# A change to a kernel

A Trainium2 kernel in raw Bass. Each change is traced through the code before it is run; then its result is given, and at the end why.

## The inputs

From the reference program:

~~~python
kernel_name = 'mk_conv_preact_d2_conv_nchw768_9aa759'
~~~

The reference program's inputs, by name, type and shape:

~~~text
x: float32 [2, 768, 64, 64]
L0_conv_in_proj_w: float32 [1536, 768]
L0_conv_conv_w: float32 [1536, 1, 3, 3]
L0_conv_conv_b: float32 [1536]
L0_conv_x_proj_w: float32 [56, 1536]
L0_conv_dt_w: float32 [1, 1536, 48]
L0_conv_dt_b: float32 [1, 1536]
L0_conv_A_log: float32 [1, 1536, 4]
L0_conv_D_param: float32 [1, 1536]
L0_conv_ln_g: float32 [1536]
L0_conv_ln_b: float32 [1536]
L0_conv_out_proj_w: float32 [768, 1536]
L1_conv_w1: float32 [2, 32, 24, 96]
L1_conv_b1: float32 [2, 32, 96]
L1_conv_w2: float32 [2, 32, 96, 24]
L1_conv_b2: float32 [2, 32, 24]
~~~

## The kernel

This version passes the check below. Parts that the changes do not touch are left out, as marked.

~~~python
from contextlib import ExitStack
import numpy as np
import concourse.bass as bass
from concourse import mybir
F32 = mybir.dt.float32
ALU = mybir.AluOpType
ACT = mybir.ActivationFunctionType
AX = mybir.AxisListType
P = 128
NB, C, H, W = 2, 768, 64, 64
L = H * W
DI = 2 * C
NS = 4
RANK = C // 16
KT = C // P
DT = DI // P
NP = DT // 2
ROWS = 4
T = ROWS * W
NCH = H // ROWS
TT = T // P
# ... lines 22 to 32 left out
SHARED = NP - 2
TAPS = [(1, 1), (0, 1), (2, 1), (1, 0), (1, 2), (0, 0), (0, 2), (2, 0), (2, 2)]
PE_TAPS = {SHARED: TAPS[:4], PE_PAIR: TAPS}
# ... lines 36 to 42 left out
def setup_stage(nc, d, k):
    with ExitStack() as ctx:
# ... lines 45 to 50 left out
        group = sb("setup_group", [P, KT, C])
        stats = sb("setup_stats", [P, L // 512, 6])
        agg = sb("setup_agg", [P, KT, NB, 2])
        moments = sb("setup_moments", [P, KT, NB, 2])
# ... lines 55 to 60 left out
        gmean = sb("setup_gmean", [P, KT * NB])
        gvar = sb("setup_gvar", [P, KT * NB])
        gsq = sb("setup_gsq", [P, KT * NB])
# ... lines 64 to 80 left out
        tiles = [(b, t) for b in range(NB) for t in range(KT)]
# ... lines 82 to 119 left out
        def _(dve):
# ... lines 121 to 139 left out
            dve.memset(k.one[:, :], 1.0)
# ... lines 141 to 157 left out
            link(dve.tensor_tensor(moments[:, :, :, 1], moments[:, :, :, 1], var, ALU.add))
# ... lines 159 to 168 left out
            both = ps_group[:, 0:KT * NB * 2].rearrange("p (t b m) -> p (t b) m", b=NB, m=2)
# ... lines 170 to 172 left out
            dve.tensor_scalar(gvar[:, :], gvar[:, :], 0.0, GN_EPS, ALU.max, ALU.add).then_inc(var_ok, 1)
# ... lines 174 to 180 left out
        def _(pe):
# ... lines 182 to 192 left out
            for c in range(KT):
                near = range(max(c - 1, 0), min(c + 2, KT))
# ... lines 195 to 198 left out
class Chunk:
    def __init__(self, c, b=None, i=None, odd=None):
# ... lines 201 to 204 left out
        fixed = isinstance(c, int)
        self.fixed = fixed
        self.there = not fixed or 1 <= c <= NB * NCH
        self.first = fixed and self.there and self.i == 0
        self.last = fixed and self.there and self.i == NCH - 1
        self.rows = ROWS - 1 if self.last else ROWS
    def __add__(self, n):
        if self.fixed:
# ... lines 213 to 224 left out
def scan_stage(nc, d, k):
    with ExitStack() as ctx:
# ... lines 227 to 238 left out
        xn = sb("xn", [P, KT, T])
        x0 = sb("x0", [P, KT, W])
# ... lines 241 to 251 left out
        xt = sb("xt", [P, TT, C])
        side = sb("side", [P, TT, C])
        row0 = sb("row0", [P, DT, W])
        ln = sb("ln", [P, 4, TT])
        ps_o = pb("ps_o", [P, TT, 2, 512])
        ps_i = pb("ps_i", [P, 512])
        ps_d = pb("ps_d", [P, 512])
        ps_x = pb("ps_x", [P, 512])
        ps_y = pb("ps_y", [P, 512])
# ... lines 261 to 265 left out
        conv_done, conv_taken = sem("conv_done"), sem("conv_taken")
        xp_done, xd_ready, bc_out, bc_in = sem("xp_done"), sem("xd_ready"), sem("bc_out"), [sem("b_in"), sem("c_in")]
# ... lines 268 to 272 left out
        ln_step, var_ready, log_ready, rstd_ready = sem("ln_step"), sem("var_ready"), sem("log_ready"), sem("rstd_ready")
        xb_ready, z_ready, zsq_ready, zst_done, zst_kept = sem("xb_ready"), sem("z_ready"), sem("zsq_ready"), sem("zst_done"), sem("zst_kept")
# ... lines 275 to 277 left out
        per_chunk = [
# ... lines 279 to 281 left out
            (y_ready, NP), (y_used, NP), (ysq_ready, NP), (tap_done, TAPPED), (conv_done, 2), (skip_ready, NP), (conv_taken, 1), (bc_out, 16), (bc_in[0], 16), (bc_in[1], 16),
            (z_ready, TT), (zsq_ready, TT), (zst_done, TT), (f1_done, TT), (f1_ready, TT),
            (ln_step, 3), (var_ready, 1), (log_ready, 1), (rstd_ready, 1), (zst_kept, 1),
            (x_normed, 1), (xp_done, 1), (xd_ready, 1), (xb_ready, 1),
# ... lines 286 to 289 left out
        xt_chunks = d.x_tok.rearrange("(g t p) c -> g p t c", t=TT, p=P)
        x2_chunks = d.x2.rearrange("(g t p) c -> g p t c", t=TT, p=P)
        z1_chunks = d.z1.rearrange("b q (i t h) c -> b i h q t c", t=TT, h=2)
        END = Chunk(NB * NCH)
        @block.sync
        def _(sp):
            def load_x(ch):
                if ch.c > 1 if ch.fixed else True:
# ... lines 298 to 302 left out
            def spread_bc(ch):
                sp.wait_ge(xd_ready, ch.c + 1)
                sp.sem_inc(turn, 1)
                for part in bc_in:
                    sp.wait_ge(part, 16 * ch.c)
                    sp.sem_inc(turn, 1)
                sp.dma_start(d.bc.rearrange("o (n t) -> (o n) t", t=T), k.xd[RANK:XR, :]).then_inc(bc_out, 16)
                sp.wait_ge(bc_out, 16 * (ch.c + 1))
                sp.sem_inc(turn, 1)
                for m, used in enumerate((dbu_ready, yc_done)):
                    sp.wait_ge(used, NP * ch.c)
                    sp.sem_inc(turn, 1)
                    sp.dma_start(bc[:, m, :, :].rearrange("p n t -> p (n t)"),
                                 d.bc[:, m * NS * T:(m + 1) * NS * T].to_broadcast([P, NS * T])).then_inc(bc_in[m], 16)
            def store(ch):
                sp.wait_ge(z_ready, TT * ch.c + TT)
                sp.sem_inc(turn, 1)
                sp.dma_start(x2_chunks[ch.c - 1], xt[:, :, :]).then_inc(x2_out, 16)
                sp.wait_ge(f1_ready, TT * ch.c + TT)
                sp.sem_inc(turn, 1)
                for h in range(2):
                    sp.dma_start(z1_chunks[ch.b, ch.i, h], side[h * W:(h + 1) * W, :, :]).then_inc(z1_out, 16)
            def body(ch):
                if (ch + 3).first:
                    sp.wait_ge(in0_done, NP)
                    load_x0((ch + 3).b)
                if (ch + -1).there:
                    store(ch + -1)
                sp.wait_ge(x2_out, 16 * ch.c)
                sp.sem_inc(turn, 1)
                sp.wait_ge(zsq_ready, TT * ch.c)
                sp.sem_inc(turn, 1)
                sp.wait_ge(f1_done, TT * ch.c)
                sp.sem_inc(turn, 1)
                sp.dma_start(xt[:, :, :], xt_chunks[ch.c - 1]).then_inc(xt_in, 16)
                if (ch + 1).there:
                    spread_bc(ch + 1)
                if (ch + 3).there:
                    load_x(ch + 3)
            load_x0(0)
            for c in range(1, 3):
                load_x(Chunk(c))
            spread_bc(Chunk(1))
            load_x(Chunk(3))
            chunk_loop(sp, body)
            store(END)
            sp.wait_ge(x2_out, 16 * (END.c + 1))
            sp.wait_ge(z1_out, 32 * (END.c + 1))
        @block.tensor
        def _(pe):
            def in_proj(ch, p):
                pe.wait_ge(xs_ready, NP * ch.c + p)
                if p == 0:
                    pe.wait_ge(x_normed, ch.c + 1)
                n = ch.rows * W
                for j in range(2):
                    m = (2 * p + j) * P
                    for t in range(KT):
                        last = pe.matmul(ps_i[:, j * T:j * T + n], k.w_in[:, t, m:m + P], xn[:, t, 0:n],
                                         start=(t == 0), stop=(t == KT - 1))
                last.then_inc(in_done, 1)
            def first_row(b, part):
                n = ROW_PARTS.index((b, part))
                pe.wait_ge(x0_normed, b + 1)
                if part.start:
                    pe.wait_ge(row0_ready, n)
                for j, m in enumerate(part):
                    for t in range(KT):
                        last = pe.matmul(ps_x[:, j * W:(j + 1) * W], k.w_in[:, t, m * P:(m + 1) * P], x0[:, t, :],
                                         start=(t == 0), stop=(t == KT - 1))
                last.then_inc(in0_done, 1)
            def convolve(ch, p):
                if p == SHARED:
                    pe.wait_ge(xd_ready, ch.c)
                    if ch.fixed and ch.c == 1:
                        pe.wait_ge(row0_ready, NP)
                else:
                    pe.wait_ge(centre_done, PE_PAIR * ch.c + PE_PAIR)
                pe.wait_ge(xs_ready, NP * ch.c + p + 1)
                if ch.first:
                    pe.wait_ge(xs_zero, 2 * NP * ch.b + p + 1)
                if ch.last:
                    pe.wait_ge(xs_zero, 2 * NP * ch.b + NP + p + 1)
                for j in range(2):
                    out = ps_x[:, j * T:(j + 1) * T].rearrange("p (r w) -> p r w", w=W)
                    for dy, dx in PE_TAPS[p]:
                        a, e = max(0, 1 - dx), W - max(0, dx - 1)
                        last = pe.matmul(out[:, :, a:e], k.conv_diag[:, DIAGS.index((p, j, (dy, dx))), :],
                                         xs[:, 2 * p + j, dy:dy + ROWS, a + dx - 1:e + dx - 1],
                                         start=((dy, dx) == TAPS[0]), stop=((dy, dx) == PE_TAPS[p][-1]), skip_group_check=True)
                last.then_inc(conv_done, 1)
# ... lines 394 to 401 stand in the diff
                for j in range(2):
                    t = 2 * p + j
                    last = pe.matmul(ps_x[0:XR, 0:T], k.w_x[:, t, :], u[:, ch.odd, t, :], start=(t == 0), stop=(t == DT - 1))
                if p == NP - 1:
                    last.then_inc(xp_done, 1)
            def step(ch, p):
                if p == 0:
                    pe.wait_ge(xd_ready, ch.c + 1)
                pe.wait_ge(delta_ready, NP * ch.c + p)
                for j in range(2):
                    m = (2 * p + j) * P
                    last = pe.matmul(ps_d[:, j * T:(j + 1) * T], k.w_dt[0:ONE + 1, m:m + P],
                                     k.xd[0:ONE + 1, :], start=True, stop=True)
                last.then_inc(dt_done, 1)
            def out_proj(ch, p, beside=None):
                pe.wait_ge(y_ready, NP * ch.c + p + 1)
# ... lines 418 to 423 stand in the diff
                    for tt in range(TT):
                        cut = slice(tt * P, (tt + 1) * P)
                        lhs = y[:, p % RING, j, cut]
                        pe.matmul(ps_o[:, tt, 0, 0:CH2 + 1], lhs, k.w_out[:, t, 0:CH2 + 1],
                                  start=(t == 0), stop=(t == DT - 1))
                        if beside is not None:
                            result_sums(beside, 2 * j + tt)
                        pe.matmul(ps_o[:, tt, 1, 0:CH2], lhs, k.w_out[:, t, CH2 + 1:C + 1],
                                  start=(t == 0), stop=(t == DT - 1))
                        last = pe.matmul(ps_y[:, tt:tt + 1], ysq[:, p % 2, j, cut], k.one[:, :],
                                         start=(t == 0 and tt == 0), stop=(t == DT - 1), skip_group_check=True)
                last.then_inc(y_used, 1)
            def transform(ch, tt):
                pe.wait_ge(z_ready, TT * ch.c + tt + 1)
                for j in range(2):
# ... lines 439 to 456 stand in the diff
                prev, nxt, far = ch + -1, ch + 1, ch + 2
                def project(p):
                    if far.there:
                        in_proj(far, p)
                if nxt.there:
                    convolve(nxt, SHARED)
                if prev.there:
                    out_proj(prev, NP - 1)
                step(ch, 2)
                project(0)
                project(1)
                step(ch, 3)
                if nxt.there:
                    convolve(nxt, PE_PAIR)
                if prev.there:
                    for tt in range(TT):
                        transform(prev, tt)
                project(2)
                step(ch, 4)
                out_proj(ch, 0)
                project(3)
# ... lines 478 to 484 stand in the diff
                if nxt.there:
                    for p in range(NP):
                        x_proj(nxt, p)
                out_proj(ch, 2)
                if nxt.there:
                    step(nxt, 0)
                project(5)
                if nxt.there:
                    step(nxt, 1)
                for p in (3, 4):
                    out_proj(ch, p)
            one, two = Chunk(1), Chunk(2)
            for p in range(NP):
                first_row(*ROW_PARTS[p])
                in_proj(one, p)
            for p in (SHARED, PE_PAIR):
                convolve(one, p)
            for p in range(3):
                in_proj(two, p)
            for p in range(NP):
                x_proj(one, p)
            step(one, 0)
            for p in range(3, NP):
                in_proj(two, p)
            step(one, 1)
            chunk_loop(pe, body)
            out_proj(END, NP - 1)
# ... lines 512 to 518 stand in the diff
                act.wait_ge(x_in, 16 * (ch.c + 1))
                for t in range(KT):
                    last = act.activation(xn[:, t, :], xn[:, t, :], ACT.Identity,
                                          bias=k.gn_shift[:, t, ch.b:ch.b + 1], scale=k.gn_scale[:, t, ch.b:ch.b + 1])
                last.then_inc(x_normed, 1)
            def norm_row(b):
                act.wait_ge(x0_in, 16 * (b + 1))
                for t in range(KT):
                    last = act.activation(x0[:, t, :], x0[:, t, :], ACT.Identity,
                                          bias=k.gn_shift[:, t, b:b + 1], scale=k.gn_scale[:, t, b:b + 1])
                last.then_inc(x0_normed, 1)
            def take_row(b, part):
                act.wait_ge(in0_done, ROW_PARTS.index((b, part)) + 1)
                act.activation(row0[:, part.start:part.stop, :], ps_x[:, 0:len(part) * W].rearrange("p (m w) -> p m w", w=W),
                               ACT.Copy).then_inc(row0_ready, 1)
            def take_xs(ch, p):
                a, e = 2 * p, 2 * p + 2
                if p == PE_PAIR:
                    act.wait_ge(conv_done, 2 * ch.c)
                else:
                    act.wait_ge(tap_done, TAPPED * (ch.c - 1) + TAP_END[p])
                if ch.first:
                    act.wait_ge(row0_ready, ROW_END[1] if ch.b else p + 1)
                    act.activation(xs[:, a:e, 1, :], row0[:, a:e, :], ACT.Copy).then_inc(xs_moved, 1)
                else:
                    act.activation(xs[:, a:e, 0:2, :], xs[:, a:e, ROWS:ROWS + 2, :], ACT.Copy).then_inc(xs_moved, 1)
                    act.wait_ge(xs_moved, NP * ch.c + p + 1)
                act.wait_ge(in_done, NP * ch.c + p + 1)
                act.activation(xs[:, a:e, 2:2 + ch.rows, :],
                               ps_i[:, :].rearrange("p (j r w) -> p j r w", j=2, w=W)[:, :, 0:ch.rows, :],
                               ACT.Copy).then_inc(xs_ready, 1)
            def centre(ch, p):
                if not ch.fixed or ch.c > 1:
                    act.wait_ge(y_ready, NP * (ch.c - 2) + p + 1)
                if p in PE_TAPS:
                    act.wait_ge(conv_done, 2 * ch.c + (p - SHARED + 1))
                else:
                    act.wait_ge(xs_ready, NP * ch.c + p + 1)
                for j in range(2):
                    t = 2 * p + j
                    if p in PE_TAPS:
                        last = act.activation(u[:, ch.odd, t, :], ps_x[:, j * T:(j + 1) * T], ACT.Identity, bias=k.conv_b[:, t:t + 1])
                    else:
                        last = act.activation(u[:, ch.odd, t, :], xs[:, t, 1:1 + ROWS, :], ACT.Identity,
                                              bias=k.conv_b[:, t:t + 1], scale=k.conv_w[:, t, 4:5])
                last.then_inc(conv_taken if p == PE_PAIR else centre_done, 1)
            def silu(ch):
                for p in range(NP):
                    if p == PE_PAIR:
                        act.wait_ge(conv_taken, ch.c + 1)
                    else:
                        act.wait_ge(tap_done, TAPPED * ch.c + TAP_END[p])
                    v = u[:, ch.odd, 2 * p:2 * p + 2, :]
                    act.activation(v, v, ACT.Silu).then_inc(u_ready, 1)
                act.preload_act_table_set("natural_log_exp_and_others")
            def take_xd(ch):
                act.wait_ge(xp_done, ch.c + 1)
                act.wait_ge(dt_done, NP * ch.c)
                act.wait_ge(bc_out, 16 * ch.c)
                act.activation(k.xd[0:XR, :], ps_x[0:XR, 0:T], ACT.Copy).then_inc(xd_ready, 1)
            def log_part(ch, p):
                n = NP * ch.c + p
                act.wait_ge(dt_done, n + 1)
                act.wait_ge(delta_ready, n)
                v = q[:, :, :].rearrange("p j n -> p (j n)")
                act.activation(v, ps_d[:, :], ACT.Abs).then_inc(abs_done, 1)
                act.wait_ge(abs_done, n + 1)
                act.activation(v, v, ACT.Exp, scale=-1.0).then_inc(exp_done, 1)
                act.wait_ge(exp_done, n + 1)
                act.activation(v, v, ACT.Ln, bias=1.0).then_inc(q_ready, 1)
            def decay(ch, p):
                act.wait_ge(delta_ready, NP * ch.c + p + 1)
                act.wait_ge(scan_done, NP * ch.c + p)
                for j in range(2):
                    for n in range(NS):
                        a = (2 * p + j) * NS + n
                        last = act.activation(da[:, j, n, 1:T + 1], delta[:, j, :], ACT.Exp, scale=k.a_neg[:, a:a + 1])
                last.then_inc(da_ready, 1)
            def times_d(ch, p):
                act.wait_ge(du_ready, NP * ch.c + p + 1)
                for j in range(2):
                    t = 2 * p + j
                    last = act.activation(u[:, ch.odd, t, :], u[:, ch.odd, t, :], ACT.Copy, scale=k.d_par[:, t:t + 1])
                last.then_inc(skip_ready, 1)
            def square(ch, p):
                act.wait_ge(y_ready, NP * ch.c + p + 1)
                act.wait_ge(y_used, NP * ch.c + p - 1)
                act.activation(ysq[:, p % 2, :, :], y[:, p % RING, :, :], ACT.Square).then_inc(ysq_ready, 1)
            def inverse_deviation(ch):
                act.wait_ge(var_ready, ch.c + 1)
                act.activation(ln[:, 3, :], ln[:, 2, :], ACT.Ln).then_inc(log_ready, 1)
                act.wait_ge(log_ready, ch.c + 1)
                act.activation(ln[:, 3, :], ln[:, 3, :], ACT.Exp, scale=-0.5).then_inc(rstd_ready, 1)
            def square_result(ch, tt):
                act.wait_ge(z_ready, TT * ch.c + tt + 1)
                act.wait_ge(z1_out, 32 * (ch.c + 1))
                act.activation(side[:, tt, :], xt[:, tt, :], ACT.Square).then_inc(zsq_ready, 1)
            def take_transform(ch, tt):
                act.wait_ge(f1_done, TT * ch.c + tt + 1)
                act.wait_ge(zst_done, TT * ch.c)
                act.activation(side[:, tt, :].rearrange("p (j c) -> p j c", j=2), ps_o[:, tt, :, 0:CH2],
                               ACT.Copy).then_inc(f1_ready, 1)
            def body(ch):
                prev, nxt, far = ch + -1, ch + 1, ch + 2
                if nxt.there:
                    take_xs(nxt, 5)
                if prev.there:
                    square(prev, 5)
                times_d(ch, 0)
                if far.there:
                    norm(far)
                act.preload_act_table_set("natural_log_exp_and_others")
                decay(ch, 1)
                log_part(ch, 2)
                if nxt.there:
                    centre(nxt, SHARED)
                for p in range(1, 4):
                    if far.there:
                        take_xs(far, p - 1)
                    if p == 1 and prev.there:
                        inverse_deviation(prev)
                    square(ch, p - 1)
                    times_d(ch, p)
                    if p == 2:
                        if nxt.there:
                            centre(nxt, PE_PAIR)
                        if prev.there:
                            for tt in range(TT):
                                take_transform(prev, tt)
                    if far.there:
                        centre(far, p - 1)
                    decay(ch, p + 1)
                    if p == 3 and prev.there:
                        for tt in range(TT):
                            square_result(prev, tt)
                    log_part(ch, p + 2)
                    if (ch + 3).first and p == 2:
                        norm_row((ch + 3).b)
                    if (ch + 3).first and p == 3:
                        for b, part in ROW_PARTS[NP:]:
                            take_row(b, part)
                if far.there:
                    take_xs(far, 3)
                square(ch, 3)
                times_d(ch, 4)
                if nxt.there:
                    silu(nxt)
                decay(ch, 5)
                if nxt.there:
                    take_xd(nxt)
                if far.there:
                    centre(far, 3)
                    take_xs(far, 4)
                if nxt.there:
                    log_part(nxt, 0)
                square(ch, 4)
                times_d(ch, 5)
                if nxt.there:
                    decay(nxt, 0)
                    log_part(nxt, 1)
            one, two = Chunk(1), Chunk(2)
            norm_row(0)
            norm(one)
            for p in range(NP):
                take_row(*ROW_PARTS[p])
                take_xs(one, p)
                if p < SHARED:
                    centre(one, p)
            norm(two)
            for p in (SHARED, PE_PAIR):
                centre(one, p)
            for p in range(2):
                take_xs(two, p)
                centre(two, p)
            silu(one)
            take_xd(one)
            log_part(one, 0)
            act.wait_ge(carry_zero, 1)
            decay(one, 0)
            for p in range(2, NP - 1):
                take_xs(two, p)
                if p < SHARED:
                    centre(two, p)
            log_part(one, 1)
            chunk_loop(act, body)
            square(END, 5)
            inverse_deviation(END)
            for tt in range(TT):
                take_transform(END, tt)
            for tt in range(TT):
                square_result(END, tt)
        @block.vector
        def _(dve):
            def convolve(ch, p):
                dve.wait_ge(centre_done, PE_PAIR * ch.c + p + 1)
                if ch.first:
                    dve.wait_ge(xs_zero, 2 * NP * ch.b + p + 1)
                if ch.last:
                    dve.wait_ge(xs_zero, 2 * NP * ch.b + NP + p + 1)
                base = TAPPED * ch.c + TAP_END[p] - 2 * len(DVE_TAPS[p])
                for n, (dy, dx) in enumerate(DVE_TAPS[p]):
                    for j in range(2):
                        t = 2 * p + j
                        if n:
                            dve.wait_ge(tap_done, base + 2 * n - 1 + j)
                        a, e = max(0, 1 - dx), W - max(0, dx - 1)
                        out = u[:, ch.odd, t, :].rearrange("p (r w) -> p r w", w=W)[:, :, a:e]
                        dve.scalar_tensor_tensor(out, xs[:, t, dy:dy + ROWS, a + dx - 1:e + dx - 1],
                                                 k.conv_w[:, t, 3 * dy + dx:3 * dy + dx + 1], out,
                                                 ALU.mult, ALU.add).then_inc(tap_done, 1)
            def softplus(ch, p):
                n = NP * ch.c + p
                dve.wait_ge(q_ready, n + 1)
                dve.wait_ge(da_ready, n)
                dve.scalar_tensor_tensor(delta[:, :, :].rearrange("p j n -> p (j n)"), ps_d[:, :], 0.0,
                                         q[:, :, :].rearrange("p j n -> p (j n)"), ALU.max, ALU.add).then_inc(delta_ready, 1)
            def times_u(ch, p):
                n = NP * ch.c + p
                dve.wait_ge(delta_ready, n + 1)
                dve.wait_ge(dbu_ready, n)
                dve.tensor_tensor(du[:, :, :], delta[:, :, :], u[:, ch.odd, 2 * p:2 * p + 2, :], ALU.mult).then_inc(du_ready, 1)
            def first_state(ch, p):
                dve.tensor_copy(st[:, :, :, 0], carry[:, 2 * p:2 * p + 2, :])
            def inflow(ch, p):
                n = NP * ch.c + p
                dve.wait_ge(sum_done, n)
                dve.wait_ge(du_ready, n + 1)
                dve.wait_ge(bc_in[0], 16 * (ch.c + 1))
                dve.tensor_tensor(st[:, :, :, 1:T + 1], du[:, :, None, :].to_broadcast([P, 2, NS, T]),
                                  bc[:, 0:1, :, :].to_broadcast([P, 2, NS, T]), ALU.mult).then_inc(dbu_ready, 1)
            def scan(ch, p):
                n = NP * ch.c + p
                dve.wait_ge(da_ready, n + 1)
                dve.wait_ge(dbu_ready, n + 1)
                states = st[:, :, :, :].rearrange("p j n t -> p (j n t)")
                dve.tensor_tensor_scan(states, da[:, :, :, :].rearrange("p j n t -> p (j n t)"), states, 0.0,
                                       ALU.mult, ALU.add).then_inc(scan_done, 1)
            def keep_state(ch, p):
                n = NP * ch.c + p
                dve.wait_ge(scan_done, n + 1)
                dve.tensor_copy(carry[:, 2 * p:2 * p + 2, :], st[:, :, :, T]).then_inc(carry_kept, 1)
            def times_c(ch, p):
                n = NP * ch.c + p
                dve.wait_ge(bc_in[1], 16 * (ch.c + 1))
                dve.wait_ge(carry_kept, n + 1)
                v = st[:, :, :, 1:T + 1]
                dve.tensor_tensor(v, v, bc[:, 1:2, :, :].to_broadcast([P, 2, NS, T]), ALU.mult).then_inc(yc_done, 1)
            def half_sum(ch, p):
                dve.wait_ge(yc_done, NP * ch.c + p + 1)
                dve.tensor_tensor(st[:, :, 0:2, 1:T + 1], st[:, :, 0:2, 1:T + 1], st[:, :, 2:4, 1:T + 1], ALU.add).then_inc(half_done, 1)
            def state_sum(ch, p):
                n = NP * ch.c + p
                dve.wait_ge(half_done, n + 1)
                dve.wait_ge(y_used, n + 1 - RING)
                dve.tensor_tensor(y[:, p % RING, :, :], st[:, :, 0, 1:T + 1], st[:, :, 1, 1:T + 1], ALU.add).then_inc(sum_done, 1)
            def skip(ch, p):
                n = NP * ch.c + p
                dve.wait_ge(sum_done, n + 1)
                dve.wait_ge(skip_ready, n + 1)
                v = y[:, p % RING, :, :]
                dve.tensor_tensor(v, v, u[:, ch.odd, 2 * p:2 * p + 2, :], ALU.add).then_inc(y_ready, 1)
            def layer_norm(ch):
                n = 3 * ch.c
                mean, sq, var = (ln[:, m, :] for m in range(3))
                dve.wait_ge(y_used, NP * ch.c + NP)
                dve.wait_ge(rstd_ready, ch.c)
                dve.tensor_scalar(mean, ps_o[:, :, 0, CH2], 1.0 / DI, None, ALU.mult).then_inc(ln_step, 1)
                dve.wait_ge(ln_step, n + 1)
                dve.tensor_tensor(sq, mean, mean, ALU.mult).then_inc(ln_step, 1)
                dve.wait_ge(ln_step, n + 2)
                dve.scalar_tensor_tensor(var, ps_y[:, 0:TT], 1.0 / DI, sq, ALU.mult, ALU.subtract).then_inc(ln_step, 1)
                dve.wait_ge(ln_step, n + 3)
                dve.tensor_scalar(var, var, 0.0, LN_EPS, ALU.max, ALU.add).then_inc(var_ready, 1)
            def result(ch):
                dve.wait_ge(rstd_ready, ch.c + 1)
                dve.wait_ge(xb_ready, ch.c + 1)
                for tt in range(TT):
                    tile = xt[:, tt, :].rearrange("p (j c) -> p j c", j=2)
                    dve.scalar_tensor_tensor(tile, ps_o[:, tt, :, 0:CH2], ln[:, 3, tt:tt + 1], tile,
                                             ALU.mult, ALU.add).then_inc(z_ready, 1)
# ... lines 799 to 805 stand in the diff
                    after, q_ = (ch, p + 1) if p + 1 < NP else (nxt, 0)
                    conv, r = (nxt, p + 2) if p + 2 < NP else (far, p + 2 - NP)
                    scan(ch, p)
# ... lines 809 to 816 stand in the diff
                    half_sum(ch, p)
                    if p == NP - 1 and ch.last and after.there:
                        dve.wait_ge(carry_kept, NP * ch.c + NP)
                        dve.memset(carry[:, :, :], 0.0).then_inc(carry_zero, 1)
                        dve.wait_ge(carry_zero, 2 + ch.b)
                    if after.there:
                        first_state(after, q_)
                    state_sum(ch, p)
                    if after.there:
                        inflow(after, q_)
                    skip(ch, p)
                    if p == 1 and prev.there:
                        result(prev)
                    if conv.there and r < PE_PAIR:
# ... lines 831 to 836 stand in the diff
            dve.memset(carry[:, :, :], 0.0).then_inc(carry_zero, 1)
            dve.wait_ge(carry_zero, 1)
            for p in range(PE_PAIR):
                convolve(one, p)
            for p in range(2):
                convolve(two, p)
            softplus(one, 0)
            times_u(one, 0)
            first_state(one, 0)
            inflow(one, 0)
            chunk_loop(dve, body)
            layer_norm(END)
            result(END)
            keep_sums(END)
        @block.gpsimd
        def _(pool):
            for s, n in per_chunk:
                pool.sem_inc(s, n)
            def edge(ch):
                for p in range(NP):
                    if ch.first:
                        if p == PE_PAIR:
                            pool.wait_ge(conv_done, 2 * ch.c)
                        else:
                            pool.wait_ge(tap_done, TAPPED * (ch.c - 1) + TAP_END[p])
                        pool.memset(xs[:, 2 * p:2 * p + 2, 0, :], 0.0).then_inc(xs_zero, 1)
                    if ch.last:
                        pool.wait_ge(xs_moved, NP * ch.c + p + 1)
                        pool.memset(xs[:, 2 * p:2 * p + 2, ROWS + 1, :], 0.0).then_inc(xs_zero, 1)
            def body(ch):
                if (ch + 2).there:
                    edge(ch + 2)
                pool.wait_ge(xt_in, 16 * (ch.c + 1))
                for tt in range(TT):
                    last = pool.tensor_tensor(xt[:, tt, :], xt[:, tt, :], k.bv[:, :], ALU.add)
                last.then_inc(xb_ready, 1)
            edge(Chunk(1))
            chunk_loop(pool, body)
def mlp_stage(nc, d, k):
    with ExitStack() as ctx:
        def sb(name, shape):
            return ctx.enter_context(nc.sbuf_tensor(name, shape, F32))
        def pb(name, shape):
            return ctx.enter_context(nc.psum_tensor(name, shape, F32))
        def sem(name):
            return ctx.enter_context(nc.semaphore(name))
        PAD = 16
        NPOS = KW * H
        QC = C // 4
        UNITS = 16
        zt = sb("zt", [P, 2, KW, C + PAD])
        zt0 = sb("zt0", [P, C + PAD])
        w1 = sb("mlp_w1", [P, BP, HM * P])
        w2 = sb("mlp_w2", [P, BP, HM, 2 * PC])
        b1 = sb("mlp_b1", [P, BP, HM])
        b2 = sb("mlp_b2", [P, BP, 2 * PC])
        f_h = sb("f_h", [P, 3, 2, H])
        i_h = sb("i_h", [P, P])
        spec = sb("spec", [P, 2, NPOS])
        hid = sb("hid", [P, 2, HM, NPOS])
        val = sb("val", [P, 2, KW // 2, 2 * PC])
        clip = sb("clip", [P, 2, KW // 2, 2 * PC])
        shr = sb("shr", [P, KW // 2, 2, C])
        inv = sb("inv", [P, KW, C])
        cols = sb("cols", [P, KW, C])
        member = sb("member", [P, KT, NG])
        ones = sb("mlp_ones", [H, P])
        gm = sb("gm", [P, NB, NG])
        gv = sb("gv", [P, NB, NG])
# ... lines 906 to 933 left out
        def images(engine, step, end=None):
# ... lines 935 to 945 left out
        def _(sp):
# ... lines 947 to 957 left out
            def store(b, n, t, quarter):
                part = slice(quarter * QC, (quarter + 1) * QC)
                hold(cols_ready, UNITS * (n + 2) + UNITS // 4 * (quarter + 1))
                if t < NST:
                    for r in range(2):
                        sp.dma_start(z2_cols[b, r, :, t * KW:(t + 1) * KW, part],
                                     cols[r * H:(r + 1) * H, :, part]).then_inc(z2_out[quarter], 16)
                else:
                    hold(z2_out[quarter], 32 * (n + 2))
                    sp.dma_start(d.z2[b, :, 0:2, part], cols[0:H, 0:2, part]).then_inc(z2_out[quarter], 32)
            def step(b, n, t):
# ... lines 969 to 974 left out
                for quarter in range(4):
# ... lines 976 to 979 left out
                    part = slice(quarter * QC, (quarter + 1) * QC)
                    for f in range(2):
                        for r in range(2):
                            sp.dma_start(inv[r * H:(r + 1) * H, f:m:2, part],
                                         shr[f * H:(f + 1) * H, 0:m // 2, r, part]).then_inc(inv_in[quarter], 16)
# ... lines 985 to 1000 left out
        def _(pe):
            pe.wait_ge(table_in, 16 * 3)
            for b in range(NB):
                for t in range(KT):
                    pe.matmul(ps_c[:, b * NG:(b + 1) * NG], k.sums[:, b, t:t + 1].to_broadcast([P, P]),
                              member[:, t, :], start=(t == 0), stop=(t == KT - 1))
# ... lines 1007 to 1033 left out
            def second(n, a, width):
# ... lines 1035 to 1037 left out
                for f in range(width // 2):
                    for t in (1, 0, 2):
# ... lines 1040 to 1042 left out
                        last = pe.matmul(out, hid[:, a % 2, t, f * P:(f + 1) * P], w,
                                         start=(t == 1), stop=(t != 1), skip_group_check=True)
# ... lines 1045 to 1107 left out
        def _(dve):
# ... lines 1109 to 1116 left out
            for b in range(NB):
                for j in range(2):
                    per_channel = (ps_h[:, 2 * b + j, 0:CH2] if b * 2 + j < HM else ps_v[:, 0, 0:CH2]).rearrange("p (g c) -> p g c", c=GC)
                    last = dve.tensor_reduce(gm[:, b, j * BP:(j + 1) * BP], per_channel, AX.X, ALU.add)
# ... lines 1121 to 1127 left out
            dve.tensor_scalar(gt[:, :, :], gv[:, :, :], 0.0, GN_EPS, ALU.max, ALU.add).then_inc(var_ok, 1)
# ... lines 1129 to 1132 left out
            for table, out in ((gv, scale), (gm, shift)):
                pairs = table[:, :, :].rearrange("p b (a e) -> p b a e", e=2)
                link(dve.tensor_scalar(pick[:, :, :], pairs[:, :, :, 0], k.mask[:, 0:1], None, ALU.mult))
                for b in range(NB):
                    last = dve.scalar_tensor_tensor(out[:, b, :], pairs[:, b, :, 1], k.mask[:, 1:2], pick[:, b, :],
                                                    ALU.mult, ALU.add)
# ... lines 1139 to 1145 left out
            def take_spec(n, a, buf, width):
# ... lines 1147 to 1150 left out
                if buf is None:
                    dve.wait_ge(spec_ready, BP * (n + 2) + a + 1)
                    dve.tensor_scalar(spec[0:H, a % 2, 0:1], spec[0:H, a % 2, 0:1], now[0:H, 1, a:a + 1], None,
                                      ALU.add).then_inc(dc_done, 1)
            def relu(n, a, width):
# ... lines 1156 to 1158 left out
                dve.tensor_scalar(hid[:, a % 2, t, 0:width * H], ps_h[:, t, 0:width * H], b1[:, a, t:t + 1], 0.0,
                                  ALU.add, ALU.max).then_inc(hid_dve, 1)
            def shrink(n, a, width):
# ... lines 1162 to 1165 left out
                dve.tensor_tensor(v, ps_v[:, a % 2, 0:m * 2 * PC].rearrange("p (f c) -> p f c", f=m),
                                  b2[:, a:a + 1, :].to_broadcast([P, m, 2 * PC]), ALU.add).then_inc(val_ready, 1)
# ... lines 1168 to 1190 left out
def last_stage(nc, d, k):
    with ExitStack() as ctx:
# ... lines 1193 to 1245 left out
        def _(dve):
            with dve.Fori(0, N // 2) as i:
                for e in range(2):
# ... lines 1249 to 1251 left out
                    for t in range(U):
                        dve.wait_ge(back, U * (m + 2) + t + 1)
                        dve.tensor_tensor(o[:, e, t, :].rearrange("p (j c) -> p j c", j=2), ps[:, e, t, :, 0:CH2],
                                          x[:, e, t, :].rearrange("p (j c) -> p j c", j=2), ALU.add).then_inc(summed, 1)
# ... lines 1256 to 1264 left out
def build(nc, d):
    with ExitStack() as kept:
# ... lines 1267 to 1269 left out
        k.sums = keep(kept, "sums", [P, NB, KT])
        k.mask = keep(kept, "mask", [P, 2])
        with ExitStack() as first:
            k.w_in = keep(first, "w_in", [P, KT, DI])
            k.w_out = keep(first, "w_out", [P, DT, C + 1])
            k.one = keep(first, "one", [P, 1])
# ... lines 1276 to 1282 left out
            k.gn_scale = keep(first, "gn_scale", [P, KT, NB])
            k.gn_shift = keep(first, "gn_shift", [P, KT, NB])
# ... lines 1285 to 1291 left out
def constants():
# ... lines 1293 to 1314 left out
    tables = dict(
        f_w=np.kron(two, f) * norm, i_w=np.kron(two, i) * norm, f_h=f_h * norm, i_h=i_h * norm,
        group=group.reshape(KT, P, C).transpose(1, 0, 2), member=member.reshape(KT, P, NG).transpose(1, 0, 2),
# ... lines 1318 to 1376 left out
~~~

## The check

Each version is built for the chip and then run in the instruction-level simulator with its race detector on. The run must end, and the outputs must be finite and agree with the reference within bounds. A version can fail by a data race, a semaphore race, a deadlock, NaN or inf, wrong values, a read of memory that it has not written, or a refusal by the build. The simulator fills memory that was never written with NaN and refuses most reads of bytes that still belong to an earlier tile.

## Change 1, to the kernel above

~~~diff
--- before.py
+++ after.py
@@ -394,8 +394,6 @@
             def x_proj(ch, p):
                 if p == 0:
                     pe.wait_ge(conv_taken, ch.c + 1)
-                    if not ch.fixed or ch.c > 1:
-                        pe.wait_ge(zst_kept, ch.c - 1)
                     if (ch + 2).first:
                         pe.wait_ge(row0_ready, ROW_END[(ch + 2).b])
                 pe.wait_ge(u_ready, NP * ch.c + p + 1)
@@ -418,6 +416,8 @@
                 if p == 0:
                     pe.wait_ge(f1_ready, TT * ch.c)
                     pe.wait_ge(var_ready, ch.c)
+                    if not ch.fixed or ch.c > 1:
+                        pe.wait_ge(zst_kept, ch.c - 1)
                 pe.wait_ge(ysq_ready, NP * ch.c + p + 1)
                 for j in range(2):
                     t = 2 * p + j
@@ -439,18 +439,13 @@
                     last = pe.matmul(ps_o[:, tt, j, 0:CH2], k.f_w[:, :], xt[:, tt, j * CH2:(j + 1) * CH2],
                                      start=True, stop=True)
                 last.then_inc(f1_done, 1)
-            def result_sums(ch, part):
-                if part == 0:
-                    if (ch + 2).there:
-                        pe.wait_ge(conv_taken, ch.c + 3)
-                    else:
-                        pe.wait_ge(xd_ready, END.c + 1)
+            def result_sums(ch, part, alone=False):
                 tt, half = part // 2, part % 2
                 if half == 0:
                     pe.wait_ge(zsq_ready, TT * ch.c + tt + 1)
                 for t in range(half * KT // 2, (half + 1) * KT // 2):
-                    last = pe.matmul(ps_x[:, t:t + 1], side[:, tt, t * P:(t + 1) * P], k.one[:, :],
-                                     start=(part == 0 and t == 0), stop=(tt == TT - 1), skip_group_check=True)
+                    last = pe.matmul(ps_y[:, TT + t:TT + t + 1], side[:, tt, t * P:(t + 1) * P], k.one[:, :],
+                                     start=(alone and part == 0 and t == 0), stop=(tt == TT - 1), skip_group_check=True)
                 if half:
                     last.then_inc(zst_done, 1)
             def body(ch):
@@ -478,7 +473,7 @@
                 step(ch, 5)
                 out_proj(ch, 1, beside=prev if prev.there else None)
                 if (ch + 3).first:
-                    pe.wait_ge(zst_kept, ch.c)
+                    pe.wait_ge(conv_taken, nxt.c + 1)
                     for b, part in ROW_PARTS[NP:]:
                         first_row(b, part)
                 project(4)
@@ -512,7 +507,9 @@
             for tt in range(TT):
                 transform(END, tt)
             for part in range(4):
-                result_sums(END, part)
+                if part == 0:
+                    pe.wait_ge(var_ready, END.c + 1)
+                result_sums(END, part, alone=True)
         @block.scalar
         def _(act):
             def norm(ch):
@@ -799,7 +796,7 @@
             def keep_sums(ch):
                 dve.wait_ge(zst_done, TT * ch.c + TT)
                 dve.wait_ge(zst_kept, ch.c)
-                dve.tensor_tensor(k.sums[:, ch.b, :], k.sums[:, ch.b, :], ps_x[:, 0:KT], ALU.add).then_inc(zst_kept, 1)
+                dve.tensor_tensor(k.sums[:, ch.b, :], k.sums[:, ch.b, :], ps_y[:, TT:TT + KT], ALU.add).then_inc(zst_kept, 1)
             def body(ch):
                 prev, nxt, far = ch + -1, ch + 1, ch + 2
                 for p in range(NP):
@@ -809,8 +806,6 @@
                     if after.there:
                         softplus(after, q_)
                     keep_state(ch, p)
-                    if p == 4 and prev.there:
-                        keep_sums(prev)
                     times_c(ch, p)
                     if after.there:
                         times_u(after, q_)
@@ -831,6 +826,8 @@
                         convolve(conv, r)
                     if p == 0 and prev.there:
                         layer_norm(prev)
+                    if p == 4 and prev.there:
+                        keep_sums(prev)
             one, two = Chunk(1), Chunk(2)
             dve.memset(da[:, :, :, 0], 0.0)
             dve.memset(k.sums[:, :, :], 0.0)
~~~

### Trace

1. Hunks in order.
- `x_proj` loses `zst_kept >= ch.c - 1`; this concerns bank `ps_x`.
- `out_proj` at p == 0 gains that wait.
- `result_sums` loses its `conv_taken`/`xd_ready` waits. Its target moves from `ps_x[:, t]` to `ps_y[:, TT + t]`, and `start` is set only when `alone`.
- `first_row` in the body waits on `conv_taken >= nxt.c + 1` instead of `zst_kept >= ch.c`.
- The END tail waits on `var_ready >= END.c + 1` and passes `alone=True`.
- `keep_sums` reads `ps_y[:, TT:TT + KT]`.
- The DVE call of `keep_sums(prev)` moves from after `keep_state` at p == 4 to the end of the p == 4 trip.

2. Shapes. TT = 256/128 = 2 and KT = 6, so the sums take columns 2..7 of `ps_y`, a [P, 512] fp32 tensor that fills one 2 KiB bank. Columns 0..1 hold the `ysq` sums of `out_proj`. The indices are in range, the DVE may read one PSUM input, and `k.sums` is in SBUF. The operands are legal.

3. Do the sums start on clean bits? `out_proj(ch, 0)` has `start=(t == 0 and tt == 0)` on `ps_y`, which clears the has_written bits of the whole bank in every quadrant written. The sums come in `out_proj(ch, 1, beside=prev)` without start. Part 0 (t = 0..2) and part 1 (t = 3..5) overwrite columns 2..7, and parts 2 and 3 accumulate onto them. No start falls between, since `out_proj(ch, 1)` has t = 2, 3. The values are right.

4. Does a later start spoil sums not yet read? The next one is in `out_proj(ch+1, 0)`, behind `zst_kept >= ch.c`. The count is 1 from `per_chunk` plus one for each kept chunk, so after `keep_sums(prev)` it is 1 + prev.c = ch.c. That start waits for the read. For c = 2 the threshold is 1, met by the initial increment; c = 1 skips the wait.

5. The tail. `out_proj(END, 5)` finishes, `layer_norm(END)` waits `y_used` and reads `ps_y[:, 0:TT]`, then raises `var_ready`. PE waits `var_ready >= END.c + 1` before the `alone` start. DVE runs `layer_norm(END)`, `result(END)`, `keep_sums(END)` in that order, and PE's transforms need only `z_ready` from `result`. There is no cycle, and the clear comes after the statistics are consumed.

6. The removed `ps_x` waits. Sums no longer touch `ps_x`, so `x_proj(nxt)` needs only that ACT has taken the convolution: `conv_taken >= ch.c + 1` stays. `first_row` now overwrites `ps_x` after `centre(nxt, PE_PAIR)`, which raises `conv_taken` to nxt.c + 1. Later `x_proj` still waits `row0_ready`. These close.

7. `side`: the squares are read behind `zsq_ready >= TT * ch.c + tt + 1`, and `take_transform` overwrites behind `zst_done >= TT * ch.c`. Neither line changed.

8. Deadlock through the new wait? `out_proj(ch, 0)` needs `keep_sums(ch-2)`, which DVE issues in body(ch-1) at p == 4. That call needs `zst_done` from PE's `out_proj(ch-1, 1)`, earlier in PE order. The later DVE position does not move past anything that PE needs before those sums. No cycle appears.

9. Now the neighbours of the read on the shared bank. In body(ch), PE writes `ps_y[:, tt:tt + 1]` in `out_proj(ch, 0)`, `(ch, 1)`, `(ch, 2)`, `(ch, 3)`, `(ch, 4)`, and in `out_proj(ch, 5)` in the next body. DVE reads `ps_y[:, 2:8]` in `keep_sums(prev)` after the p == 4 trip. Its waits are `zst_done >= TT * prev.c + TT` and `zst_kept >= prev.c`. `zst_done` is raised inside `out_proj(ch, 1)` by part 3, before the final `ps_y` matmul of that same call, so even this count does not cover all of its `ps_y` writes.

10. Does something order `out_proj(ch, 4)` with that read? Its waits are `y_ready >= NP * ch.c + 5`, raised by `skip(ch, 4)`, and `ysq_ready >= NP * ch.c + 5`, raised by ACT's `square(ch, 4)`, which itself needs that `y_ready` and an older `y_used`. In the DVE stream `skip(ch, 4)` comes before `convolve(far, 0)` and `keep_sums(prev)`. So PE may start `out_proj(ch, 4)` without the read having happened. In the other direction, DVE waits for no `y_used` of index 4: `state_sum(ch, 4)` waits `y_used >= NP * ch.c + 5 - RING`, which concerns an earlier pair. Neither side waits for the other.

11. Numbers for ch.c = 2. `skip` lifts `y_ready` to 17. PE needs `y_ready >= 17` and `ysq_ready >= 17`, then writes columns 0 and 1 of `ps_y`. DVE does `convolve(Chunk 4, 0)`, then finds `zst_done >= 4` already met and reads columns 2..7. At the last chunk, `far.there` is false, so the convolve is absent and the read follows `skip(END, 4)` closely.

12. Could `out_proj(ch, 5)` collide as well? It needs `y_ready` from `skip(ch, 5)`, issued after `keep_sums` on DVE's in-order queue. That one is held. The unordered pair is `out_proj(ch, 4)`, with `out_proj(ch, 3)` also possible depending on RING, whose line is left out.

13. Are disjoint columns enough? The Trainium skill's page on PSUM says that two engines touching one bank in one 32-partition quadrant collide even at disjoint columns, and that a read against a TensorE write raises `PSUM_COLLISION`. Both accesses span all 128 partitions. Before the change, the `ps_x` sums were read with PE held by `zst_kept` in `x_proj`, and `layer_norm` reads `ps_y` with PE held by `var_ready`. The moved sums have no such hold against p = 4.

14. Weighing. Values, starts, the tail and the semaphore counts hold up. The fault is the bank of `ps_y`, written by PE in `out_proj(ch, 4)` while DVE's `keep_sums(prev)` may read it. It first arises in body of chunk 2. A detector that works from ordering should report it on any schedule; one that checked only bytes would see disjoint columns. The forecast is a data race of the PSUM bank kind.

Verdict before the run: it fails with a data race (chance of passing: 20 in 100).

### Result

The version failed with a data race.

~~~text
PsumBankConflict: PSUM bank conflict (core 0): DVE READ(ps_y) and the earlier PE WRITE(ps_y) both use PSUM bank 7, partitions 0-31, and nothing orders them: the earlier instruction is PE instruction #668 and engine DVE is only synchronized with PE instructions through #638.
Prior Instruction I-1800 :  PE Matmult out=[dt.float32@ps_y_set+1:[[512, 128], [1, 1]]] in=[dt.float32@one_set:[[1, 128], [1, 1]], dt.float32@ysq_set+128:[[1024, 128], [1, 128]]] start_tensor_calc=False stop_tensor_calc=False tile_size=(128, 128) tile_position=(0, 0) 
Current Instruction I-8510 : DVE TensorTensor wait:S[zst_kept]>=R[DVE_tmp_8194] out=[dt.float32@sums_set:[[12, 128], [1, 6]]] in=[dt.float32@sums_set:[[12, 128], [1, 6]], dt.float32@ps_y_set+2:[[512, 128], [1, 6]]] op=AluOpType.add  update:S[zst_kept]++1
~~~

## Trying a fix

Steps 9, 10 and 14 found it: PE #668 writes `ps_y` column 1, and DVE's `keep_sums` read knows PE only through #638. `ysq` offset 128 means even p, likely 2. The repair needs both directions: DVE after `out_proj(ch, 1)`, PE's `out_proj(ch, 2)` after the read.

~~~diff
--- before.py
+++ after.py
@@ -419,4 +419,6 @@
                     if not ch.fixed or ch.c > 1:
                         pe.wait_ge(zst_kept, ch.c - 1)
+                if p == 2:
+                    pe.wait_ge(zst_kept, ch.c)
                 pe.wait_ge(ysq_ready, NP * ch.c + p + 1)
                 for j in range(2):
@@ -828,4 +830,5 @@
                         layer_norm(prev)
                     if p == 4 and prev.there:
+                        dve.wait_ge(y_used, NP * ch.c + 2)
                         keep_sums(prev)
             one, two = Chunk(1), Chunk(2)
~~~

The `y_used` wait covers every `ps_y` write through pair 1, and `zst_kept >= ch.c` holds pairs 2 to 5 until the read; chunk 1 meets it by the initial count. The risk is a deadlock: `state_sum(ch, 4)` precedes the read and waits `y_used >= NP * ch.c + 5 - RING`, so RING must be at least 3, which is likely since `ysq` uses a literal 2. `skip_ready` needs only pair 1. A pass is expected. Chance of passing: 86 in 100.

The patched version passed the check.

The pass confirms that the two waits close the conflict with the sums kept in `ps_y`; neither wait was tested alone, and the patched version was not run on a chip. The try credits steps 10 and 14, but they name pair 4, and the message fits pair 2. Nor did the repair need both directions. `skip(ch, 4)` already waits for `skip_ready`, which ACT's `times_d(ch, 4)` raises after `square(ch, 3)` has waited `y_used >= NP * ch.c + 2`, so the added `y_used` wait orders nothing new. The `zst_kept` wait at p == 2 cures the fault. It holds pair 2, and `step(nxt, 0)` and `project(5)` behind it, until the read; pairs 3 and 4 are newly held only at the last chunk. The `zst_kept` wait at p == 0 is now implied by the previous chunk's wait at p == 2 and could go. RING, a left-out line, was guessed; at 2 or less `state_sum(ch, 4)` would wait for `out_proj(ch, 2)`, which waits for the later read, so the pass shows that it is at least 3.

## Why change 1 failed

The rule, in the message and on the Trainium skill's page on PSUM, goes by bank and quadrant, so a read needs order against every write of another engine there, whichever columns it touches. Before the change, `zst_kept` in `x_proj` and `first_row` held the next `ps_x` writes until the sums were read. On a chip an actual overlap raises `PSUM_COLLISION` and can return wrong sums; how often is not run.

The trace in hindsight. The forecast of the kind of failure was right, but the pair it named was not. Step 9 and the bank rule in step 13 decided it, and they hold. Steps 10, 12 and 14 call `out_proj(ch, 4)` unordered, which is false wherever `nxt.there`: PE first runs `step(nxt, 1)`, whose `delta_ready` wait needs `softplus(nxt, 0)`, issued after `keep_sums(prev)` on DVE's in-order queue. Step 11 leaves out this wait for chunk 2, and the last sentence of step 13 misses the same hold. Only at the last chunk, where that step is absent, are pairs 3 and 4 open. Step 12 listed `out_proj(ch, 4)` and, depending on RING, `out_proj(ch, 3)`, but left out `out_proj(ch, 2)`, which the gap of 30 instructions fits: after the last matmul of `out_proj(ch, 1)` come 12 of `project(4)`, 12 of `x_proj` and 6 of `out_proj(ch, 2)`, the sixth of which writes column 1 from `ysq` offset 128. DVE's `y_used` wait at p = 4 covers pairs up to 4 - RING, so pair 2 stays open if RING is 3 or more. The result settles the doubt left in step 14: the checker works by bank and partitions. The failing run stopped at the conflict and could not show the clean findings of steps 3 to 8; the patched version, which keeps those lines, passed.

To carry over. When a small accumulation is moved into spare columns of a PSUM bank that another group keeps writing, check that the other engine's read is ordered against every matmul, earlier or later, into the same bank and quadrant, not only against the next start flag.
